# A change to a kernel

A Trainium2 kernel in raw Bass for eight cores. Each change is traced through the code before it is run; then its result is given, and at the end why.

## The reference

~~~python
import numpy as np
import jax
import jax.numpy as jnp
def _softmax(x, axis=-1):
    return jax.nn.softmax(x, axis=axis)
def _gelu(x):
    return jax.nn.gelu(x, approximate=True)
def _silu(x):
    return jax.nn.silu(x)
def _sigmoid(x):
    return jax.nn.sigmoid(x)
def _layernorm(x, axis=-1, eps=1e-05):
    m = jnp.mean(x, axis=axis, keepdims=True)
    v = jnp.var(x, axis=axis, keepdims=True)
    return (x - m) / jnp.sqrt(v + eps)
def _scatter_add(tgt, idx, src, axis=0):
    return tgt.at[idx].add(src)
def _segment_sum(src, seg, n):
    return jax.ops.segment_sum(src, seg, n)
kernel_name = 'mk_rec_standalone_d1_rec_r8_0b0195'
def setup_inputs(seed: int=0):
    np.random.seed(seed)
    _w = jnp.asarray
    def _rec_inputs():
        import jax
        import jax.numpy as jnp
        _rk = jax.random.key(seed)
        r_inputs = -0.000849101 + 1.0004 * jax.random.normal(jax.random.fold_in(_rk, 1), (512, 39, 16), jnp.float32)
        return r_inputs
    r_inputs = _rec_inputs()
    def _L0_rec_setup():
        import jax, jax.numpy as jnp
        import numpy as np
        B, F0, D = (256, 39, 16)
        CROSS = [128, 128, 128]
        key = jax.random.key(seed)
        k0, k1, k2, k3 = jax.random.split(key, 4)
        inputs = jax.random.normal(k0, (B, F0, D), dtype=jnp.float32)
        f0 = jax.random.normal(k1, (F0 * F0, CROSS[0]), dtype=jnp.float32) * 0.05
        f1 = jax.random.normal(k2, (CROSS[0] * F0, CROSS[1]), dtype=jnp.float32) * 0.05
        f2 = jax.random.normal(k3, (CROSS[1] * F0, CROSS[2]), dtype=jnp.float32) * 0.05
        return {'inputs': inputs, 'f0': f0, 'f1': f1, 'f2': f2}
    _L0_rec_all = _L0_rec_setup()
    _L0_rec_in = {k: v for k, v in _L0_rec_all.items() if k in ('f0', 'f1', 'f2')}
    del _L0_rec_all
    return {'r_inputs': r_inputs, 'L0_rec_f0': _L0_rec_in['f0'], 'L0_rec_f1': _L0_rec_in['f1'], 'L0_rec_f2': _L0_rec_in['f2']}
def reference(r_inputs, L0_rec_f0, L0_rec_f1, L0_rec_f2):
    import jax
    import jax.numpy as jnp
    def _L0_rec_ref(inputs, f0, f1, f2):
        import jax, jax.numpy as jnp
        import numpy as np
        B, F0, D = (256, 39, 16)
        CROSS = [128, 128, 128]
        filters = [f0, f1, f2]
        x0 = inputs
        xk = inputs
        outs = []
        for W in filters:
            b, f, d = x0.shape
            g = xk.shape[1]
            z = jnp.einsum('bfd,bgd->bfgd', x0, xk).reshape(b, f * g, d)
            cur = jnp.einsum('bpd,pm->bmd', z, W)
            outs.append(cur)
            xk = cur
        result = jnp.concatenate(outs, axis=1)
        return jnp.sum(result, axis=-1)
    y = _L0_rec_ref(r_inputs, L0_rec_f0, L0_rec_f1, L0_rec_f2)
    return y
_drawn_inputs = setup_inputs
def setup_inputs(seed=0):
    import zlib
    import numpy as np
    out = dict(_drawn_inputs(seed))
    spreads = {}
    factors = {}
    for name, (base, spread) in spreads.items():
        noise = np.random.default_rng([zlib.crc32(name.encode()), seed]).standard_normal(out[name].shape)
        drawn = base * np.exp(spread * noise) if base else spread * noise
        out[name] = jnp.asarray(drawn.astype(out[name].dtype))
    for name, factor in factors.items():
        out[name] = (out[name] * factor).astype(out[name].dtype)
    return out
~~~

## The kernel

This version passes the check below.

~~~python
from contextlib import ExitStack
import concourse.bass as bass
from concourse import mybir
ALU = mybir.AluOpType
ACT = mybir.ActivationFunctionType
F32 = mybir.dt.float32
F32R = mybir.dt.float32r
BF16 = mybir.dt.bfloat16
U8 = mybir.dt.uint8
AX_X = mybir.AxisListType.X
NCORES = 8
BATCH, F, D, M = 512, 39, 16, 128
B = BATCH // NCORES
N = B * D
P = 128
FULL = 6
PT = FULL + 1
RES = FULL
RES_ROW = 32
RES_TERMS = 3
RES_PAIRS = F * (F + 1) // 2 - FULL * P
RES_ROWS = (RES_TERMS - 1) * RES_ROW + RES_PAIRS
BW = N // 2
NB = N // BW
HEADS = 4
HW = N // HEADS
REST_ROW = 64
ROWS_HL = REST_ROW + F
SEL = (PT + 1) * P // 4
SEL_FIRST = 2
AT_FIRST = SEL_FIRST * P // 4
W0_PARTS = [(0, 1), (1, 2), (2, 4), (4, 7)]
TILE = 128
TILES = N // TILE
BT = TILE // D
F1 = F + 1
GF = 4
PIECES = [(f, min(GF, F - f)) for f in range(0, F, GF)]
NG = len(PIECES)
HALF = GF * M // 2
S_PARTS = [[(0, F1)]] * (TILES - 1) + [[(0, 8), (8, F1)]]
CHAINS = 2
KINDS = ["svsvsvsvvv"] * (TILES - 1) + ["ssvsvsvvvv"]
STEPS = [(j, i) for j in range(TILES) for i in range(NG)]
V_STEPS = [(j, i) for j, i in STEPS if KINDS[j][i] == "v"]
S_STEPS = [(j, i) for j, i in STEPS if KINDS[j][i] != "v"]
V_AT = {step: k for k, step in enumerate(V_STEPS)}
S_AT = {step: k for k, step in enumerate(S_STEPS)}
V_OF = [[i for i in range(NG) if KINDS[j][i] == "v"] for j in range(TILES)]
S_OF = [[i for i in range(NG) if KINDS[j][i] == "s"] for j in range(TILES)]
V_OPS = [sum(PIECES[i][1] for _, i in V_STEPS[:k]) for k in range(len(V_STEPS) + 1)]
RING = 3
W2_LOADS = [(i, min(i + 2, NG)) for i in range(0, NG, 2)]
WARM, WARM_GAP, WARM_COLS = 37, 6, 128
SHIFT_ORDER = [-1, 0, 1, 2, RES, 3, 4, 5]
L1_ORDER = [0, 1, 2, 3, 4, RES, 5]
SHIFTED = [(k, t) for k in range(NB) for t in SHIFT_ORDER]
SHIFT_AT = {item: u for u, item in enumerate(SHIFTED)}
AHEAD = 3
TWO_SHIFTS = [(0, 0), (0, 5)]
SEL_PARTS = [(-1, 0), (0, 1), (2, 4)]
SEL_BY_DVE = (1, 2)
SEL_BY_ACT = (4, PT)
SYM_AFTER = [[], [0], [1, 2]]
SPLIT = [(0, -1), (0, 0)]
X_PARTS = [(0, AT_FIRST + BW), (AT_FIRST + BW, SEL + N)]
X1L_AT = {(1, 1): 1}
Y1_AT = {(2, 1): 1}
SUM_AT = {(j + 1, 6): j for j in range(TILES - 2)}
STORE_AT = {(j + 1, 9): j for j in range(TILES - 2)}
QUADS = 4
QUAD_F = [[10, 10, 10, 9], [8, 9, 11, 11]]
QUAD_OF = [[quad for r in range(max(counts)) for quad in range(QUADS) if r < counts[quad]] for counts in QUAD_F]
BH = B // 2
ADDS = [[(g, g - 1) for g in range(1, len(groups))] for groups in S_OF]
A_TILES = [j for j in range(TILES) if "a" in KINDS[j]]
S_MAX = [max(len(groups) for groups in S_OF[i::2]) for i in range(2)]
def added_at(j, g):
    return max(k + 1 for k, add in enumerate(ADDS[j]) if g in add)
def rows_of(t):
    return RES_ROWS if t == RES else P
def pairs():
    four = [RES_PAIRS + 1 + (F - RES_PAIRS) * i // 11 for i in range(11)]
    partners = [[(f + s) % F for s in range(F // 2 + 1)] for f in range(F)]
    spare = [1 if f < RES_PAIRS else 0 if f in four else 2 for f in range(F)]
    for v in four:
        need = 4
        for s in range(F // 2, 0, -1):
            u = (v - s) % F
            if need and spare[u] and v in partners[u]:
                partners[u].remove(v)
                partners[v].append(u)
                spare[u] -= 1
                need -= 1
    left = [partners[f].pop() for f in range(RES_PAIRS)]
    base = [r % RES_ROW if r < RES_TERMS * RES_ROW and r % RES_ROW < RES_PAIRS else None for r in range(P)]
    others = [f for f in range(RES_PAIRS, F) for _ in range(4 if f in four else 3)]
    base = [others.pop(0) if f is None else f for f in base]
    chunks = [[partners[f].pop(0) for f in base] for _ in range(FULL)]
    copies = [left[r % RES_ROW] if r % RES_ROW < RES_PAIRS else None for r in range(RES_ROWS)]
    return base, chunks + [copies]
def cin(nc, xrows, xcols, xdiag, w0, w1, w2, y12t, y3):
    with ExitStack() as ctx:
        def sb(name, shape, dt=F32):
            return ctx.enter_context(nc.sbuf_tensor(name, shape, dt))
        def ps(name):
            return ctx.enter_context(nc.psum_tensor(name, [P, GF * M], F32))
        def sem(name):
            return ctx.enter_context(nc.semaphore(name))
        xrow = sb("xrow", [F, SEL + N])
        xhl = sb("xhl", [ROWS_HL, N], F32R)
        sel = sb("sel", [ROWS_HL, PT + 1, P], F32R)
        base = sb("base", [P, N])
        z = sb("z", [P, FULL, N])
        zres = sb("zres", [RES_ROWS, N], F32R)
        w0pair = sb("w0pair", [P, PT, 2, M])
        w0sym = sb("w0sym", [P, PT, M])
        w0res = sb("w0res", [RES_ROWS, M], F32R)
        w1raw = sb("w1raw", [P, F * M])
        w2raw = sb("w2raw", [P, F * M])
        w1h = sb("w1h", [P, F * M], F32R)
        w1l = sb("w1l", [P, F * M], F32R)
        x1h = sb("x1h", [P, N], F32R)
        x1l = sb("x1l", [P, N], F32R)
        xcol = sb("xcol", [P, TILES * F])
        acc = [sb(f"acc{i}", [P, CHAINS * M]) for i in range(2)]
        prod = [[sb(f"prod{i}_{g}", [P, GF * M]) for g in range(S_MAX[i])] for i in range(2)]
        first_group = sb("first_group", [P, GF * M])
        q = sb("q", [P, M])
        x2 = [sb(f"x2{i}", [P, M]) for i in range(2)]
        xd = sb("xd", [P, TILES * BT * F1])
        S = sb("S", [P, F1, B])
        y1 = sb("y1", [P, B])
        y3s = sb("y3s", [BH, 2, M])
        zeros = sb("zeros", [P, WARM_COLS], BF16)
        table = sb("table", [1, 8], BF16)
        vbank = [ps(f"vbank{i}") for i in range(RING)]
        sbank = [ps(f"sbank{i}") for i in range(RING)]
        l1bank = ps("l1bank")
        Sbank = ps("Sbank")
        Sbanks = [[l1bank if j in (0, 2) else Sbank, sbank[1]] for j in range(TILES)]
        y3bank = [l1bank, vbank[0]]
        l1out = [l1bank[:, :], Sbank[:, :]]
        shift_banks = [vbank[0], sbank[0], vbank[1], sbank[1], vbank[2], sbank[2]]
        zeros_ready = sem("zeros_ready")
        table_ready = sem("table_ready")
        x_loaded = [sem(f"x_loaded{i}") for i in range(len(X_PARTS))]
        gap_ready = sem("gap_ready")
        head_ready = sem("head_ready")
        rest_ready = sem("rest_ready")
        sel_ready = sem("sel_ready")
        sel_act_ready = sem("sel_act_ready")
        sel_dve_ready = sem("sel_dve_ready")
        half_full = sem("half_full")
        shift_full = sem("shift_full")
        base_ready = sem("base_ready")
        w0_loaded = [sem(f"w0_loaded{i}") for i in range(len(W0_PARTS))]
        w1_loaded = [sem(f"w1_loaded{i}") for i in range(NG)]
        w2_loaded = [sem(f"w2_loaded{i}") for i in range(len(W2_LOADS))]
        xcol_loaded = sem("xcol_loaded")
        xd_loaded = sem("xd_loaded")
        w0sym_ready = sem("w0sym_ready")
        w0res_ready = sem("w0res_ready")
        res_full = sem("res_full")
        res_head_ready = sem("res_head_ready")
        res_ready = sem("res_ready")
        z_ready = sem("z_ready")
        l1_done = sem("l1_done")
        x1h_ready = sem("x1h_ready")
        x1l_ready = sem("x1l_ready")
        l1_free = sem("l1_free")
        w1h_ready = sem("w1h_ready")
        w1l_ready = sem("w1l_ready")
        v_full = sem("v_full")
        v_ops = sem("v_ops")
        s_full = sem("s_full")
        s_done = sem("s_done")
        first_sum_ready = sem("first_sum_ready")
        fold_ready = sem("fold_ready")
        last_x2_ready = sem("last_x2_ready")
        adds_done = [sem(f"adds_done{j}") for j in range(TILES)]
        q_ready = sem("q_ready")
        x2_ready = sem("x2_ready")
        S_full = sem("S_full")
        S_stored = sem("S_stored")
        y3_full = [sem(f"y3_full{quad}") for quad in range(QUADS)]
        y3_first = sem("y3_first")
        y3_summed = sem("y3_summed")
        y_stored = sem("y_stored")
        def cols(f, n):
            return slice(f * M, (f + n) * M)
        def S_in(j, part):
            f0, f1 = S_PARTS[j][part]
            return Sbanks[j][part][:, 0:BT * (f1 - f0)].rearrange("p (b f) -> p f b", f=f1 - f0)
        def load_w1(engine, i):
            f, n = PIECES[i]
            engine.dma_start(w1raw[:, cols(f, n)], w1[:, cols(f, n)]).then_inc(w1_loaded[i], 16)
        def shift_bank(k, t):
            return shift_banks[SHIFT_AT[k, t] % len(shift_banks)]
        def split_bank(t, half):
            return (Sbank if t == 0 else l1bank) if half else shift_bank(0, t)
        def cols_of(k):
            return slice(k * BW, (k + 1) * BW)
        def x_in(c0, c1):
            at = AT_FIRST if c1 <= BW else SEL
            return xrow[:, at + c0:at + c1]
        def sel_in(t0, t1):
            at = 0 if t1 < SEL_FIRST else BW
            c0, c1 = (t0 + 1) * P // 4, (t1 + 1) * P // 4
            return xrow[:, at + c0:at + c1].bitcast(U8).rearrange("p (t r) -> p t r", r=P)
        def sel_out(row, t0, t1):
            return sel[row:row + F, t0 + 1:t1 + 1, :]
        block = ctx.enter_context(nc.Block())
        @block.sync
        def _(sp):
            c0, c1 = X_PARTS[0]
            sp.dma_start(xrow[:, c0:c1], xrows[:, c0:c1]).then_inc(x_loaded[0], 16)
            for part, (t0, t1) in enumerate(W0_PARTS):
                sp.dma_start(w0pair[:, t0:t1, :, :], w0[:, t0:t1, :, :]).then_inc(w0_loaded[part], 16)
            for i in range(NG):
                load_w1(sp, i)
            sp.dma_start(xcol[:, :], xcols[:, :]).then_inc(xcol_loaded, 16)
            sp.dma_start(xd[:, :], xdiag[:, :]).then_inc(xd_loaded, 16)
            for part, (i0, i1) in enumerate(W2_LOADS):
                at = slice(PIECES[i0][0] * M, sum(PIECES[i1 - 1]) * M)
                sp.dma_start(w2raw[:, at], w2[:, at]).then_inc(w2_loaded[part], 16)
            sp.wait_ge(l1_free, NB)
            sp.dma_start(y12t[0:M, :], y1[:, :]).then_inc(y_stored, 16)
            sp.wait_ge(y3_summed, QUADS - 1)
            sp.dma_start(y3[0:BH, :], y3s[:, 0, :]).then_inc(y_stored, 16)
            sp.wait_ge(S_stored, TILES - 1 + len(S_PARTS[-1]))
            sp.dma_start(y12t[M:2 * M, :], S[:, F, :]).then_inc(y_stored, 16)
            sp.wait_ge(y3_summed, 2 * (QUADS - 1))
            sp.dma_start(y3[BH:B, :], y3s[:, 1, :]).then_inc(y_stored, 16)
            sp.wait_ge(y_stored, 4 * 16)
        @block.tensor
        def _(pe):
            def shift(k, t):
                u = SHIFT_AT[k, t]
                if (k, t) in SPLIT:
                    pe.wait_ge(sel_ready, 2 * (SPLIT.index((k, t)) + 1))
                    for half in range(2):
                        at = slice(half * HW, (half + 1) * HW)
                        if t < 0:
                            pe.wait_ge(rest_ready, half + 1)
                        pe.matmul(split_bank(t, half)[:, at], sel[:, t + 1, :], xhl[:, at],
                                  start=True, stop=True).then_inc(shift_full if half else half_full, 1)
                    return
                if t < 0:
                    pe.wait_ge(rest_ready, (k + 1) * HEADS // NB)
                if k == 0 and t in [a for a, _ in SEL_PARTS]:
                    pe.wait_ge(sel_ready, 2 * ([a for a, _ in SEL_PARTS].index(t) + 1))
                if (k, t) == (0, SEL_BY_DVE[0]):
                    pe.wait_ge(sel_dve_ready, 2)
                if (k, t) == (0, RES):
                    pe.wait_ge(sel_act_ready, 2)
                if u >= len(shift_banks):
                    was = SHIFTED[u - len(shift_banks)]
                    if was[1] < 0:
                        pe.wait_ge(base_ready, was[0] + 2)
                    elif was[1] == RES:
                        pe.wait_ge(res_ready, was[0] + 1)
                    else:
                        pe.wait_ge(z_ready, was[0] * FULL + was[1] + 1)
                r = rows_of(max(t, 0))
                pe.matmul(shift_bank(k, t)[0:r, :], sel[:, t + 1, 0:r], xhl[:, cols_of(k)],
                          start=True, stop=True).then_inc(shift_full, 1)
            def layer1(k, t):
                if k == 0 and t in [a for a, _ in W0_PARTS]:
                    pe.wait_ge(w0sym_ready, [a for a, _ in W0_PARTS].index(t) + 1)
                if t == RES:
                    if k == 0:
                        pe.wait_ge(w0res_ready, 2)
                    pe.wait_ge(res_ready, k + 1)
                    pe.matmul(l1out[k], w0res[:, :], zres[:, cols_of(k)], start=False, stop=False)
                    return
                pe.wait_ge(z_ready, k * FULL + t + 1)
                mm = pe.matmul(l1out[k], w0sym[:, t, :], z[:, t, cols_of(k)],
                               start=(t == L1_ORDER[0]), stop=(t == L1_ORDER[-1]))
                if t == L1_ORDER[-1]:
                    mm.then_inc(l1_done, 1)
            def scores(j, i):
                f, n = PIECES[i]
                if KINDS[j][i] == "v":
                    k, bank, full = V_AT[j, i], vbank, v_full
                else:
                    k, bank, full = S_AT[j, i], sbank, s_full
                if j == 0:
                    pe.wait_ge(w1l_ready, i + 1)
                if i == 0 and j * TILE % BW == 0:
                    pe.wait_ge(x1l_ready, j * TILE // BW + 1)
                if k >= RING and KINDS[j][i] == "v":
                    pe.wait_ge(v_ops, V_OPS[k - RING + 1])
                elif k >= RING:
                    pe.wait_ge(s_done, k - RING + 1)
                out = bank[k % RING][:, 0:n * M]
                at = slice(j * TILE, (j + 1) * TILE)
                h, l = x1h[:, at], x1l[:, at]
                wh, wl = w1h[:, cols(f, n)], w1l[:, cols(f, n)]
                if i % 2 == 0:
                    pe.matmul(out, h, wh, start=True, stop=False)
                    pe.matmul(out, h, wl, start=False, stop=False)
                    pe.matmul(out, l, wh, start=False, stop=True).then_inc(full, 1)
                else:
                    pe.matmul(out, l, wh, start=True, stop=False)
                    pe.matmul(out, h, wh, start=False, stop=False)
                    pe.matmul(out, h, wl, start=False, stop=True).then_inc(full, 1)
            def sum_d(j):
                if j == TILES - 1:
                    pe.wait_ge(last_x2_ready, 1)
                else:
                    pe.wait_ge(x2_ready, j + 1)
                if j == 0:
                    pe.wait_ge(xd_loaded, 16)
                if j < 2:
                    pe.wait_ge(l1_free, j + 1)
                else:
                    pe.wait_ge(S_stored, j - 1 if j < 4 else j)
                x = xd[:, j * BT * F1:(j + 1) * BT * F1].rearrange("p (b f) -> p b f", f=F1)
                for part, (f0, f1) in enumerate(S_PARTS[j]):
                    pe.matmul(Sbanks[j][part][:, 0:BT * (f1 - f0)], x2[j % 2][:, :], x[:, :, f0:f1],
                              start=True, stop=True).then_inc(S_full, 1)
            def keep_warm(bank, n):
                for _ in range(n):
                    pe.matmul(bank[:, 0:WARM_COLS], zeros[:, 0:P], zeros[:, :], start=True, stop=True)
            def fields_to_y3(half):
                for part in range(len(W2_LOADS)):
                    pe.wait_ge(w2_loaded[part], 16)
                for f in range(F):
                    if half == 0 and f == 0:
                        pe.wait_ge(S_stored, TILES // 2)
                    if half == 1 and f in [f0 for f0, _ in S_PARTS[-1]]:
                        pe.wait_ge(S_stored, TILES + [f0 for f0, _ in S_PARTS[-1]].index(f))
                    quad = QUAD_OF[half][f]
                    last = f == F - 1 - QUAD_OF[half][::-1].index(quad)
                    mm = pe.matmul(y3bank[half][BH * quad:BH * (quad + 1), 0:M], S[:, f, half * BH:(half + 1) * BH],
                                   w2raw[:, cols(f, 1)], start=(f < QUADS), stop=last)
                    if last:
                        mm.then_inc(y3_full[quad], 1)
            pe.wait_ge(zeros_ready, 1)
            keep_warm(vbank[0], WARM)
            for item in SHIFTED[:AHEAD]:
                shift(*item)
            keep_warm(vbank[2], WARM_GAP)
            todo = SHIFTED[AHEAD:]
            for k in range(NB):
                for t in L1_ORDER:
                    layer1(k, t)
                    for _ in range(2 if (k, t) in TWO_SHIFTS else 1):
                        if todo:
                            shift(*todo.pop(0))
            for j, i in STEPS:
                scores(j, i)
                if (j, i) in SUM_AT:
                    sum_d(SUM_AT[j, i])
            sum_d(TILES - 2)
            fields_to_y3(0)
            pe.wait_ge(s_done, len(S_STEPS))
            sum_d(TILES - 1)
            fields_to_y3(1)
        @block.scalar
        def _(act):
            def head_w1(i):
                f, n = PIECES[i]
                act.wait_ge(w1_loaded[i], 16)
                act.activation(w1h[:, cols(f, n)], w1raw[:, cols(f, n)], ACT.Copy).then_inc(w1h_ready, 1)
            def head_x(part):
                at = slice(part * HW, (part + 1) * HW)
                act.activation(xhl[0:F, at], x_in(at.start, at.stop), ACT.Copy).then_inc(head_ready, 1)
            def copy_half_base(half):
                at = slice(half * HW, (half + 1) * HW)
                act.wait_ge(shift_full if half else half_full, 1)
                act.activation(base[:, at], split_bank(-1, half)[:, at], ACT.Copy).then_inc(base_ready, 1)
            def copy_base(k):
                act.wait_ge(shift_full, SHIFT_AT[k, -1] + 1)
                act.activation(base[:, cols_of(k)], shift_bank(k, -1)[:, :], ACT.Copy).then_inc(base_ready, 1)
            def head_res(k):
                act.wait_ge(res_full, k + 1)
                act.activation(zres[:, cols_of(k)], shift_bank(k, RES)[0:RES_ROWS, :], ACT.Copy).then_inc(res_head_ready, 1)
            def head_x1(k):
                act.wait_ge(l1_done, k + 1)
                act.activation(x1h[:, cols_of(k)], l1out[k], ACT.Copy).then_inc(x1h_ready, 1)
            def store_S(j):
                for part, (f0, f1) in enumerate(S_PARTS[j]):
                    act.wait_ge(S_full, j + part + 1)
                    act.activation(S[:, f0:f1, j * BT:(j + 1) * BT], S_in(j, part), ACT.Copy).then_inc(S_stored, 1)
            def first_y3(half):
                act.wait_ge(y3_full[0], half + 1)
                act.activation(y3s[:, half, :], y3bank[half][0:BH, 0:M], ACT.Copy).then_inc(y3_first, 1)
            def wait_until_free(j, g):
                if j >= 2 and g == len(S_OF[j - 2]) - 1:
                    act.wait_ge(x2_ready, j - 1)
                elif j >= 2 and g < len(S_OF[j - 2]):
                    act.wait_ge(adds_done[j - 2], added_at(j - 2, g))
            def scale(j, i):
                k = S_AT[j, i]
                f, n = PIECES[i]
                if KINDS[j][i] == "a":
                    if A_TILES.index(j):
                        act.wait_ge(first_sum_ready, A_TILES.index(j))
                    out = first_group
                else:
                    g = S_OF[j].index(i)
                    out = prod[j % 2][g]
                    wait_until_free(j, g)
                act.wait_ge(s_full, k + 1)
                for e in range(n):
                    op = act.activation(out[:, e * M:(e + 1) * M], sbank[k % RING][:, e * M:(e + 1) * M],
                                        ACT.Copy, scale=xcol[:, j * F + f + e:j * F + f + e + 1])
                op.then_inc(s_done, 1)
            c0, c1 = X_PARTS[1]
            act.dma_start(xrow[:, c0:c1], xrows[:, c0:c1]).then_inc(x_loaded[1], 16)
            act.wait_ge(zeros_ready, 1)
            act.activation(table[:, :], zeros[0:1, 0:8], ACT.Copy).then_inc(table_ready, 1)
            act.wait_ge(gap_ready, 1)
            act.wait_ge(x_loaded[0], 16)
            head_x(0)
            head_x(1)
            act.wait_ge(gap_ready, 2)
            act.wait_ge(x_loaded[1], 16)
            act.activation(sel_out(0, *SEL_BY_ACT), sel_in(*SEL_BY_ACT), ACT.Copy).then_inc(sel_act_ready, 1)
            copy_half_base(0)
            copy_half_base(1)
            act.activation(sel_out(REST_ROW, *SEL_BY_ACT), sel_in(*SEL_BY_ACT), ACT.Copy).then_inc(sel_act_ready, 1)
            act.wait_ge(x_loaded[1], 16)
            head_x(2)
            head_x(3)
            head_w1(0)
            head_res(0)
            head_w1(1)
            head_w1(2)
            copy_base(1)
            for i in range(3, 6):
                head_w1(i)
            head_x1(0)
            head_res(1)
            for i in range(6, NG):
                head_w1(i)
            head_x1(1)
            act.wait_ge(xcol_loaded, 16)
            for j, i in STEPS:
                if KINDS[j][i] != "v":
                    scale(j, i)
                if (j, i) in STORE_AT:
                    store_S(STORE_AT[j, i])
            store_S(TILES - 2)
            first_y3(0)
            store_S(TILES - 1)
            first_y3(1)
        @block.vector
        def _(dve):
            def rest_x(part):
                at = slice(part * HW, (part + 1) * HW)
                dve.wait_ge(head_ready, part + 1)
                dve.tensor_tensor(xhl[REST_ROW:ROWS_HL, at], x_in(at.start, at.stop), xhl[0:F, at].bitcast(F32),
                                  ALU.subtract).then_inc(rest_ready, 1)
            def products(k, t):
                r = rows_of(t)
                if k and t == 0:
                    dve.wait_ge(base_ready, 3)
                dve.wait_ge(shift_full, SHIFT_AT[k, t] + 1)
                dve.tensor_tensor(z[0:r, t, cols_of(k)], shift_bank(k, t)[0:r, :], base[0:r, cols_of(k)],
                                  ALU.mult).then_inc(z_ready, 1)
            def half_product(half):
                at = slice(half * HW, (half + 1) * HW)
                dve.wait_ge(base_ready, half + 1)
                if half:
                    dve.wait_ge(shift_full, SHIFT_AT[0, 0] + 1)
                else:
                    dve.wait_ge(half_full, 2)
                op = dve.tensor_tensor(z[:, 0, at], split_bank(0, half)[:, at], base[:, at], ALU.mult)
                if half:
                    op.then_inc(z_ready, 1)
            def res_product(k):
                dve.wait_ge(shift_full, SHIFT_AT[k, RES] + 1)
                bank = shift_bank(k, RES)[0:RES_ROWS, :]
                dve.tensor_tensor(bank, bank, base[0:RES_ROWS, cols_of(k)], ALU.mult).then_inc(res_full, 1)
            def res_rest(k):
                dve.wait_ge(res_head_ready, k + 1)
                out = zres[RES_ROW:RES_ROW + RES_PAIRS, cols_of(k)]
                dve.tensor_tensor(out, shift_bank(k, RES)[RES_ROW:RES_ROW + RES_PAIRS, :], out.bitcast(F32),
                                  ALU.subtract).then_inc(res_ready, 1)
            def rest_x1(k):
                dve.wait_ge(x1h_ready, k + 1)
                dve.tensor_tensor(x1l[:, cols_of(k)], l1out[k], x1h[:, cols_of(k)].bitcast(F32),
                                  ALU.subtract).then_inc(x1l_ready, 1)
            def sum_y1(k):
                at = slice(k * BW // D, (k + 1) * BW // D)
                dve.tensor_reduce(y1[:, at], l1out[k].rearrange("p (b d) -> p b d", d=D),
                                  AX_X, ALU.add).then_inc(l1_free, 1)
            def sum_y3(half):
                for quad in range(1, QUADS):
                    dve.wait_ge(y3_full[quad], half + 1)
                    if quad == 1:
                        dve.wait_ge(y3_first, half + 1)
                    else:
                        dve.wait_ge(y3_summed, half * (QUADS - 1) + quad - 1)
                    dve.tensor_tensor(y3s[:, half, :], y3bank[half][BH * quad:BH * (quad + 1), 0:M], y3s[:, half, :],
                                      ALU.add).then_inc(y3_summed, 1)
            def scale_and_sum(j, i):
                k = V_AT[j, i]
                f, n = PIECES[i]
                if i == V_OF[j][0] and j >= 2:
                    dve.wait_ge(x2_ready, j - 1)
                if i == V_OF[j][0] and j in A_TILES:
                    dve.wait_ge(s_done, S_AT[j, KINDS[j].index("a")] + 1)
                    dve.tensor_tensor(acc[j % 2][:, :], first_group[:, 0:HALF], first_group[:, HALF:2 * HALF],
                                      ALU.add).then_inc(first_sum_ready, 1)
                dve.wait_ge(v_full, k + 1)
                for e in range(n):
                    a = acc[j % 2][:, e % CHAINS * M:(e % CHAINS + 1) * M]
                    x = xcol[:, j * F + f + e:j * F + f + e + 1]
                    src = vbank[k % RING][:, e * M:(e + 1) * M]
                    if i == V_OF[j][0] and e < CHAINS and j not in A_TILES:
                        op = dve.tensor_scalar(a, src, x, None, ALU.mult)
                    else:
                        if i == V_OF[j][0] and e < CHAINS:
                            dve.wait_ge(first_sum_ready, A_TILES.index(j) + 1)
                        else:
                            dve.wait_ge(v_ops, V_OPS[k] + e + 1 - CHAINS)
                        op = dve.scalar_tensor_tensor(a, src, x, a, ALU.mult, ALU.add)
                    op.then_inc(v_ops, 1)
            def fold_last():
                j = TILES - 1
                dve.wait_ge(v_ops, V_OPS[V_AT[j, V_OF[j][-1]] + 1])
                dve.wait_ge(S_full, j - 1)
                dve.tensor_tensor(x2[j % 2][:, :], acc[j % 2][:, 0:M], acc[j % 2][:, M:2 * M],
                                  ALU.add).then_inc(fold_ready, 1)
                dve.wait_ge(fold_ready, 1)
                dve.wait_ge(q_ready, 1)
                dve.tensor_tensor(x2[j % 2][:, :], x2[j % 2][:, :], q[:, :], ALU.add).then_inc(last_x2_ready, 1)
            dve.memset(xhl[F // 32 * 32:REST_ROW, :].bitcast(F32), 0.0).then_inc(gap_ready, 1)
            dve.memset(sel[F // 32 * 32:REST_ROW, :, :].bitcast(F32), 0.0).then_inc(gap_ready, 1)
            dve.wait_ge(x_loaded[0], 16)
            rest_x(0)
            rest_x(1)
            dve.wait_ge(gap_ready, 2)
            dve.wait_ge(x_loaded[1], 16)
            dve.tensor_copy(sel_out(0, *SEL_BY_DVE), sel_in(*SEL_BY_DVE)).then_inc(sel_dve_ready, 1)
            dve.tensor_copy(sel_out(REST_ROW, *SEL_BY_DVE), sel_in(*SEL_BY_DVE)).then_inc(sel_dve_ready, 1)
            half_product(0)
            half_product(1)
            products(0, 1)
            products(0, 2)
            res_product(0)
            products(0, 3)
            products(0, 4)
            res_rest(0)
            products(0, 5)
            for t in range(3):
                products(1, t)
            res_product(1)
            products(1, 3)
            res_rest(1)
            products(1, 4)
            products(1, 5)
            rest_x1(0)
            sum_y1(0)
            dve.wait_ge(xcol_loaded, 16)
            for j, i in STEPS:
                if KINDS[j][i] == "v":
                    scale_and_sum(j, i)
                if (j, i) in X1L_AT:
                    rest_x1(X1L_AT[j, i])
                if (j, i) in Y1_AT:
                    sum_y1(Y1_AT[j, i])
            fold_last()
            sum_y3(0)
            sum_y3(1)
        @block.gpsimd
        def _(pool):
            def symmetrise(part):
                t0, t1 = W0_PARTS[part]
                pool.wait_ge(w0_loaded[part], 16)
                pool.tensor_tensor(w0sym[:, t0:t1, :], w0pair[:, t0:t1, 0, :], w0pair[:, t0:t1, 1, :],
                                   ALU.add).then_inc(w0sym_ready, 1)
            def rest_w1(i):
                f, n = PIECES[i]
                pool.wait_ge(w1h_ready, i + 1)
                pool.tensor_tensor(w1l[:, cols(f, n)], w1raw[:, cols(f, n)], w1h[:, cols(f, n)].bitcast(F32),
                                   ALU.subtract).then_inc(w1l_ready, 1)
            def add(j, k):
                into, other = ADDS[j][k]
                pool.wait_ge(s_done, S_AT[j, S_OF[j][into]] + 1)
                if k:
                    pool.wait_ge(adds_done[j], k)
                p, o = prod[j % 2][into], prod[j % 2][other]
                pool.tensor_tensor(p[:, :], o[:, :], p[:, :], ALU.add).then_inc(adds_done[j], 1)
            def fold(j):
                adds = ADDS[j]
                p = prod[j % 2][adds[-1][0]]
                pool.wait_ge(adds_done[j], len(adds))
                pool.tensor_tensor(p[:, 0:HALF], p[:, 0:HALF], p[:, HALF:2 * HALF], ALU.add).then_inc(adds_done[j], 1)
                pool.wait_ge(adds_done[j], len(adds) + 1)
                if j == TILES - 1:
                    pool.tensor_tensor(q[:, :], p[:, 0:M], p[:, M:2 * M], ALU.add).then_inc(q_ready, 1)
                    return
                pool.wait_ge(v_ops, V_OPS[V_AT[j, V_OF[j][-1]] + 1])
                pool.tensor_tensor(p[:, 0:HALF], p[:, 0:HALF], acc[j % 2][:, :], ALU.add).then_inc(adds_done[j], 1)
                if j >= 2:
                    pool.wait_ge(S_full, j - 1)
                pool.wait_ge(adds_done[j], len(adds) + 2)
                pool.tensor_tensor(x2[j % 2][:, :], p[:, 0:M], p[:, M:2 * M], ALU.add).then_inc(x2_ready, 1)
            pool.memset(zeros[:, :], 0.0).then_inc(zeros_ready, 1)
            pool.wait_ge(gap_ready, 2)
            pool.wait_ge(x_loaded[0], 16)
            pool.wait_ge(zeros_ready, 1)
            for part, (t0, t1) in enumerate(SEL_PARTS):
                if t1 >= SEL_FIRST:
                    pool.wait_ge(x_loaded[1], 16)
                if part:
                    pool.wait_ge(sel_ready, 2 * part)
                if part > 1 and SYM_AFTER[part - 1]:
                    pool.wait_ge(w0sym_ready, 1)
                pool.tensor_copy(sel_out(0, t0, t1), sel_in(t0, t1)).then_inc(sel_ready, 1)
                pool.wait_ge(sel_ready, 2 * part + 1)
                pool.tensor_copy(sel_out(REST_ROW, t0, t1), sel_in(t0, t1)).then_inc(sel_ready, 1)
                if part:
                    pool.wait_ge(sel_ready, 2 * part + 2)
                    for k in SYM_AFTER[part]:
                        symmetrise(k)
            pool.wait_ge(x_loaded[1], 16)
            pool.wait_ge(head_ready, HEADS)
            pool.wait_ge(w0sym_ready, len(W0_PARTS) - 1)
            pool.tensor_tensor(xhl[REST_ROW:ROWS_HL, BW:N], x_in(BW, N), xhl[0:F, BW:N].bitcast(F32),
                               ALU.subtract).then_inc(rest_ready, HEADS // NB)
            pool.wait_ge(rest_ready, HEADS)
            symmetrise(len(W0_PARTS) - 1)
            pool.wait_ge(w0sym_ready, len(W0_PARTS))
            last = RES_ROWS - RES_PAIRS
            pool.tensor_copy(w0res[:, :], w0sym[0:RES_ROWS, RES, :]).then_inc(w0res_ready, 1)
            pool.wait_ge(w0res_ready, 1)
            pool.tensor_tensor(w0res[last:RES_ROWS, :], w0sym[last:RES_ROWS, RES, :], w0res[last:RES_ROWS, :].bitcast(F32),
                               ALU.subtract).then_inc(w0res_ready, 1)
            pool.wait_ge(w0res_ready, 2)
            for i in range(NG):
                rest_w1(i)
            for j in range(TILES):
                for k in range(len(ADDS[j])):
                    add(j, k)
                fold(j)
_INS = ["xrows", "xcols", "xdiag", "w0", "w1", "w2"]
def kernel(r_inputs, L0_rec_f0, L0_rec_f1, L0_rec_f2):
    import numpy as np
    import concourse.bacc as bacc
    from concourse.bass_utils import run_bass_kernel_spmd
    x_all = np.asarray(r_inputs)
    f0 = np.asarray(L0_rec_f0).reshape(F, F, M)
    w0 = np.zeros((2, PT, P, M), f0.dtype)
    base, chunks = pairs()
    selects = np.zeros((F, PT + 1, P), np.uint8)
    selects[base, 0, np.arange(P)] = 1
    for t, partners in enumerate(chunks):
        for r, (f, g) in enumerate(zip(base, partners)):
            if g is None:
                continue
            selects[g, t + 1, r] = 1
            w0[0, t, r] = f0[f, g]
            if f != g:
                w0[1, t, r] = f0[g, f]
    w0 = w0.transpose(2, 1, 0, 3)
    selects = selects.reshape(F, -1).view(f0.dtype)
    w1, w2 = (np.asarray(w).reshape(F, M, M).transpose(1, 0, 2).reshape(M, F * M) for w in (L0_rec_f1, L0_rec_f2))
    in_maps = []
    for core in range(NCORES):
        x = x_all[core * B:(core + 1) * B]
        rows = x.transpose(1, 0, 2).reshape(F, N)
        tiles = x.transpose(0, 2, 1).reshape(TILES, TILE, F)
        xcols = tiles.transpose(1, 0, 2).reshape(TILE, -1)
        diag = np.zeros((TILE, TILES, BT, F1), x.dtype)
        for b in range(BT):
            diag[b * D:(b + 1) * D, :, b, :F] = tiles[:, b * D:(b + 1) * D, :].transpose(1, 0, 2)
            diag[b * D:(b + 1) * D, :, b, F] = 1
        xrows = np.concatenate([selects[:, :AT_FIRST], rows[:, :BW], selects[:, AT_FIRST:], rows[:, BW:]], axis=1)
        arrays = (xrows, xcols, diag.reshape(TILE, -1), w0, w1, w2)
        in_maps.append({n: np.ascontiguousarray(a) for n, a in zip(_INS, arrays)})
    nc = bacc.Bacc("TRN2", target_bir_lowering=False)
    args = [nc.dram_tensor(n, a.shape, F32, kind="ExternalInput").ap() for n, a in in_maps[0].items()]
    y12t = nc.dram_tensor("y12t", (2 * M, B), F32, kind="ExternalOutput").ap()
    y3 = nc.dram_tensor("y3", (B, M), F32, kind="ExternalOutput").ap()
    cin(nc, *args, y12t, y3)
    r = run_bass_kernel_spmd(nc, in_maps, core_ids=list(range(NCORES)))
    out = []
    for res in r.results:
        out.append(np.concatenate([res["y12t"].T, res["y3"]], axis=1))
    return np.ascontiguousarray(np.concatenate(out, axis=0))
~~~

## The check

Each version is built for the chip and then run in the instruction-level simulator with its race detector on. The run must end, and the outputs must be finite and agree with the reference within bounds. A version can fail by a data race, a semaphore race, a deadlock, NaN or inf, wrong values, a read of memory that it has not written, or a refusal by the build. The simulator fills memory that was never written with NaN and refuses most reads of bytes that still belong to an earlier tile. The race detector takes semaphore waits and drains, with what follows from them, as order. Queue order serves between TensorE's matmuls and transposes, except in the row-tile case below; on another engine it does not order a compute instruction's write after an earlier compute instruction's read, whatever the distance. It also counts as data races, when nothing orders them, two engines on one PSUM bank and 32-partition quadrant, reads included; two matmuls from different row tiles of one tiling mode into one bank and quadrant; and two Pool instructions in which different Q7 cores both read or both write the same 16 partitions, the cores being counted from each operand's start partition. A wait on an engine's compute instruction covers its earlier compute instructions. Most reads of SBUF or PSUM bytes last written under another tensor's name are refused, padding included.

## Change 1, to the kernel above

~~~diff
--- before.py
+++ after.py
@@ -27,7 +27,7 @@
 REST_ROW = 64
 ROWS_HL = REST_ROW + F
 SEL = (PT + 1) * P // 4
-SEL_FIRST = 2
+SEL_FIRST = 1
 AT_FIRST = SEL_FIRST * P // 4
 W0_PARTS = [(0, 1), (1, 2), (2, 4), (4, 7)]
 TILE = 128
@@ -51,18 +51,16 @@
 V_OPS = [sum(PIECES[i][1] for _, i in V_STEPS[:k]) for k in range(len(V_STEPS) + 1)]
 RING = 3
 W2_LOADS = [(i, min(i + 2, NG)) for i in range(0, NG, 2)]
-WARM, WARM_GAP, WARM_COLS = 37, 6, 128
+WARM, WARM_GAP, WARM_COLS = 36, 5, 128
 SHIFT_ORDER = [-1, 0, 1, 2, RES, 3, 4, 5]
 L1_ORDER = [0, 1, 2, 3, 4, RES, 5]
-SHIFTED = [(k, t) for k in range(NB) for t in SHIFT_ORDER]
+SHIFTED = [(0, t) for t in SHIFT_ORDER[1:]] + [(1, t) for t in SHIFT_ORDER]
 SHIFT_AT = {item: u for u, item in enumerate(SHIFTED)}
-AHEAD = 3
+AHEAD = 2
 TWO_SHIFTS = [(0, 0), (0, 5)]
-SEL_PARTS = [(-1, 0), (0, 1), (2, 4)]
-SEL_BY_DVE = (1, 2)
+SEL_PARTS = [(0, 1), (1, 2), (2, 4)]
 SEL_BY_ACT = (4, PT)
 SYM_AFTER = [[], [0], [1, 2]]
-SPLIT = [(0, -1), (0, 0)]
 X_PARTS = [(0, AT_FIRST + BW), (AT_FIRST + BW, SEL + N)]
 X1L_AT = {(1, 1): 1}
 Y1_AT = {(2, 1): 1}
@@ -99,7 +97,7 @@
     chunks = [[partners[f].pop(0) for f in base] for _ in range(FULL)]
     copies = [left[r % RES_ROW] if r % RES_ROW < RES_PAIRS else None for r in range(RES_ROWS)]
     return base, chunks + [copies]
-def cin(nc, xrows, xcols, xdiag, w0, w1, w2, y12t, y3):
+def cin(nc, xrows, xbase, xcols, xdiag, w0, w1, w2, y12t, y3):
     with ExitStack() as ctx:
         def sb(name, shape, dt=F32):
             return ctx.enter_context(nc.sbuf_tensor(name, shape, dt))
@@ -150,9 +148,9 @@
         rest_ready = sem("rest_ready")
         sel_ready = sem("sel_ready")
         sel_act_ready = sem("sel_act_ready")
-        sel_dve_ready = sem("sel_dve_ready")
         half_full = sem("half_full")
         shift_full = sem("shift_full")
+        base_loaded = sem("base_loaded")
         base_ready = sem("base_ready")
         w0_loaded = [sem(f"w0_loaded{i}") for i in range(len(W0_PARTS))]
         w1_loaded = [sem(f"w1_loaded{i}") for i in range(NG)]
@@ -197,16 +195,17 @@
             engine.dma_start(w1raw[:, cols(f, n)], w1[:, cols(f, n)]).then_inc(w1_loaded[i], 16)
         def shift_bank(k, t):
             return shift_banks[SHIFT_AT[k, t] % len(shift_banks)]
-        def split_bank(t, half):
-            return (Sbank if t == 0 else l1bank) if half else shift_bank(0, t)
+        def split_bank(half):
+            return Sbank if half else shift_bank(0, 0)
         def cols_of(k):
             return slice(k * BW, (k + 1) * BW)
         def x_in(c0, c1):
             at = AT_FIRST if c1 <= BW else SEL
             return xrow[:, at + c0:at + c1]
         def sel_in(t0, t1):
-            at = 0 if t1 < SEL_FIRST else BW
-            c0, c1 = (t0 + 1) * P // 4, (t1 + 1) * P // 4
+            u0, u1 = (PT, PT + 1) if t0 < 0 else (t0, t1)
+            at = 0 if u1 <= SEL_FIRST else BW
+            c0, c1 = u0 * P // 4, u1 * P // 4
             return xrow[:, at + c0:at + c1].bitcast(U8).rearrange("p (t r) -> p t r", r=P)
         def sel_out(row, t0, t1):
             return sel[row:row + F, t0 + 1:t1 + 1, :]
@@ -237,27 +236,26 @@
         def _(pe):
             def shift(k, t):
                 u = SHIFT_AT[k, t]
-                if (k, t) in SPLIT:
-                    pe.wait_ge(sel_ready, 2 * (SPLIT.index((k, t)) + 1))
+                if (k, t) == (0, 0):
+                    pe.wait_ge(sel_ready, 2)
                     for half in range(2):
                         at = slice(half * HW, (half + 1) * HW)
-                        if t < 0:
-                            pe.wait_ge(rest_ready, half + 1)
-                        pe.matmul(split_bank(t, half)[:, at], sel[:, t + 1, :], xhl[:, at],
+                        pe.wait_ge(rest_ready, half + 1)
+                        pe.matmul(split_bank(half)[:, at], sel[:, t + 1, :], xhl[:, at],
                                   start=True, stop=True).then_inc(shift_full if half else half_full, 1)
                     return
                 if t < 0:
                     pe.wait_ge(rest_ready, (k + 1) * HEADS // NB)
                 if k == 0 and t in [a for a, _ in SEL_PARTS]:
                     pe.wait_ge(sel_ready, 2 * ([a for a, _ in SEL_PARTS].index(t) + 1))
-                if (k, t) == (0, SEL_BY_DVE[0]):
-                    pe.wait_ge(sel_dve_ready, 2)
+                if (k, t) == (1, -1):
+                    pe.wait_ge(sel_act_ready, 4)
                 if (k, t) == (0, RES):
                     pe.wait_ge(sel_act_ready, 2)
                 if u >= len(shift_banks):
                     was = SHIFTED[u - len(shift_banks)]
                     if was[1] < 0:
-                        pe.wait_ge(base_ready, was[0] + 2)
+                        pe.wait_ge(base_ready, 1)
                     elif was[1] == RES:
                         pe.wait_ge(res_ready, was[0] + 1)
                     else:
@@ -367,10 +365,6 @@
             def head_x(part):
                 at = slice(part * HW, (part + 1) * HW)
                 act.activation(xhl[0:F, at], x_in(at.start, at.stop), ACT.Copy).then_inc(head_ready, 1)
-            def copy_half_base(half):
-                at = slice(half * HW, (half + 1) * HW)
-                act.wait_ge(shift_full if half else half_full, 1)
-                act.activation(base[:, at], split_bank(-1, half)[:, at], ACT.Copy).then_inc(base_ready, 1)
             def copy_base(k):
                 act.wait_ge(shift_full, SHIFT_AT[k, -1] + 1)
                 act.activation(base[:, cols_of(k)], shift_bank(k, -1)[:, :], ACT.Copy).then_inc(base_ready, 1)
@@ -408,6 +402,7 @@
                     op = act.activation(out[:, e * M:(e + 1) * M], sbank[k % RING][:, e * M:(e + 1) * M],
                                         ACT.Copy, scale=xcol[:, j * F + f + e:j * F + f + e + 1])
                 op.then_inc(s_done, 1)
+            act.dma_start(base[:, 0:BW], xbase[:, :]).then_inc(base_loaded, 16)
             c0, c1 = X_PARTS[1]
             act.dma_start(xrow[:, c0:c1], xrows[:, c0:c1]).then_inc(x_loaded[1], 16)
             act.wait_ge(zeros_ready, 1)
@@ -419,9 +414,9 @@
             act.wait_ge(gap_ready, 2)
             act.wait_ge(x_loaded[1], 16)
             act.activation(sel_out(0, *SEL_BY_ACT), sel_in(*SEL_BY_ACT), ACT.Copy).then_inc(sel_act_ready, 1)
-            copy_half_base(0)
-            copy_half_base(1)
             act.activation(sel_out(REST_ROW, *SEL_BY_ACT), sel_in(*SEL_BY_ACT), ACT.Copy).then_inc(sel_act_ready, 1)
+            act.activation(sel_out(0, -1, 0), sel_in(-1, 0), ACT.Copy).then_inc(sel_act_ready, 1)
+            act.activation(sel_out(REST_ROW, -1, 0), sel_in(-1, 0), ACT.Copy).then_inc(sel_act_ready, 1)
             act.wait_ge(x_loaded[1], 16)
             head_x(2)
             head_x(3)
@@ -457,18 +452,18 @@
             def products(k, t):
                 r = rows_of(t)
                 if k and t == 0:
-                    dve.wait_ge(base_ready, 3)
+                    dve.wait_ge(base_ready, 1)
                 dve.wait_ge(shift_full, SHIFT_AT[k, t] + 1)
                 dve.tensor_tensor(z[0:r, t, cols_of(k)], shift_bank(k, t)[0:r, :], base[0:r, cols_of(k)],
                                   ALU.mult).then_inc(z_ready, 1)
             def half_product(half):
                 at = slice(half * HW, (half + 1) * HW)
-                dve.wait_ge(base_ready, half + 1)
                 if half:
                     dve.wait_ge(shift_full, SHIFT_AT[0, 0] + 1)
                 else:
-                    dve.wait_ge(half_full, 2)
-                op = dve.tensor_tensor(z[:, 0, at], split_bank(0, half)[:, at], base[:, at], ALU.mult)
+                    dve.wait_ge(base_loaded, 16)
+                    dve.wait_ge(half_full, 1)
+                op = dve.tensor_tensor(z[:, 0, at], split_bank(half)[:, at], base[:, at], ALU.mult)
                 if half:
                     op.then_inc(z_ready, 1)
             def res_product(k):
@@ -534,10 +529,6 @@
             dve.wait_ge(x_loaded[0], 16)
             rest_x(0)
             rest_x(1)
-            dve.wait_ge(gap_ready, 2)
-            dve.wait_ge(x_loaded[1], 16)
-            dve.tensor_copy(sel_out(0, *SEL_BY_DVE), sel_in(*SEL_BY_DVE)).then_inc(sel_dve_ready, 1)
-            dve.tensor_copy(sel_out(REST_ROW, *SEL_BY_DVE), sel_in(*SEL_BY_DVE)).then_inc(sel_dve_ready, 1)
             half_product(0)
             half_product(1)
             products(0, 1)
@@ -606,7 +597,7 @@
             pool.wait_ge(x_loaded[0], 16)
             pool.wait_ge(zeros_ready, 1)
             for part, (t0, t1) in enumerate(SEL_PARTS):
-                if t1 >= SEL_FIRST:
+                if t1 > SEL_FIRST:
                     pool.wait_ge(x_loaded[1], 16)
                 if part:
                     pool.wait_ge(sel_ready, 2 * part)
@@ -639,7 +630,7 @@
                 for k in range(len(ADDS[j])):
                     add(j, k)
                 fold(j)
-_INS = ["xrows", "xcols", "xdiag", "w0", "w1", "w2"]
+_INS = ["xrows", "xbase", "xcols", "xdiag", "w0", "w1", "w2"]
 def kernel(r_inputs, L0_rec_f0, L0_rec_f1, L0_rec_f2):
     import numpy as np
     import concourse.bacc as bacc
@@ -659,7 +650,7 @@
             if f != g:
                 w0[1, t, r] = f0[g, f]
     w0 = w0.transpose(2, 1, 0, 3)
-    selects = selects.reshape(F, -1).view(f0.dtype)
+    selects = np.roll(selects, -1, axis=1).reshape(F, -1).view(f0.dtype)
     w1, w2 = (np.asarray(w).reshape(F, M, M).transpose(1, 0, 2).reshape(M, F * M) for w in (L0_rec_f1, L0_rec_f2))
     in_maps = []
     for core in range(NCORES):
@@ -672,7 +663,7 @@
             diag[b * D:(b + 1) * D, :, b, :F] = tiles[:, b * D:(b + 1) * D, :].transpose(1, 0, 2)
             diag[b * D:(b + 1) * D, :, b, F] = 1
         xrows = np.concatenate([selects[:, :AT_FIRST], rows[:, :BW], selects[:, AT_FIRST:], rows[:, BW:]], axis=1)
-        arrays = (xrows, xcols, diag.reshape(TILE, -1), w0, w1, w2)
+        arrays = (xrows, rows[base, :BW], xcols, diag.reshape(TILE, -1), w0, w1, w2)
         in_maps.append({n: np.ascontiguousarray(a) for n, a in zip(_INS, arrays)})
     nc = bacc.Bacc("TRN2", target_bir_lowering=False)
     args = [nc.dram_tensor(n, a.shape, F32, kind="ExternalInput").ap() for n, a in in_maps[0].items()]
~~~

### Trace

1. Diff in order.
- `SEL_FIRST` 2→1, so AT_FIRST = 32. WARM is 36 and WARM_GAP is 5.
- `SHIFTED` loses (0,-1), AHEAD = 2, and `SEL_PARTS` is [(0,1),(1,2),(2,4)]. `SEL_BY_DVE` and `SPLIT` are gone.
- `cin` gains `xbase`. The semaphore `sel_dve_ready` is dropped and `base_loaded` is new.
- `split_bank(half)` uses vbank[0] and Sbank. `sel_in` is re-indexed, with the base selector in the last slot.
- PE: the first shift is (0,0), split in halves and waiting on `rest_ready`. (1,-1) waits on `sel_act_ready` 4. A base reuse waits on `base_ready` 1.
- ACT: `copy_half_base` is removed. A DMA into base[:, 0:512] and two selector copies are added.
- DVE: selector copies and two waits are removed; `half_product` waits on `base_loaded`.
- Pool: the condition on x_loaded[1] becomes `t1 > SEL_FIRST`.
- Host: `np.roll` of the selectors, a new array `rows[base, :BW]`, and a longer `_INS`.

2. Host layout. The rolled selectors put slot t at index t and base at index 7. xrow holds selector 0 at 0:32, x at 32:544, selectors 1..7 at 544:768 and the other x at 768:1280. `sel_in(0,1)` gives 0:32. `sel_in(1,2)` gives 512+32 = 544:576. `sel_in(-1,0)` gives 512+224 = 736:768. `x_in(0,256)` gives 32:288 and `x_in(512,1024)` gives 768:1280. Part 0 of the load is 0:544 and part 1 is 544:1280. Pool's (0,1) copy reads only part 0, and parts 1 and 2 wait for x_loaded[1]. The layout is consistent.

3. Operands. `xbase` is [128, 512] float32, and the destination base[:, 0:512] has the same shape. The argument order matches `_INS`. The ACT selector copies read U8 from partitions 0:39 and write rows 0 and 64, the same form as the existing ones. Slot 0 of `sel` is now written by ACT after `act.wait_ge(gap_ready, 2)`, so the memset of rows 32:64 is ordered before it. (1,-1) waits on `sel_act_ready` 4, and ACT increments it exactly four times. No new tensor is placed in SBUF or PSUM.

4. Banks. u: (0,0)=0, (0,1)=1, (0,2)=2, (0,RES)=3, (0,3)=4, (0,4)=5, (0,5)=6, (1,-1)=7, (1,0)=8, (1,1)=9, (1,2)=10, (1,RES)=11, (1,3)=12, (1,4)=13, (1,5)=14. Reuse waits:
- u6 after (0,0): z_ready 1, incremented by the second half product, which covers the first.
- u7: z_ready 2. u8: z_ready 3. u9: res_ready 1.
- u10, u11, u12: z_ready 4, 5, 6.
- u13 after (1,-1): base_ready 1, the only increment, made by `copy_base(1)`.
- u14: z_ready 7.
Sbank takes half 1 of (0,0), and layer1(1,0) rewrites it after z_ready 7. The scores start after z_ready 12 and res_ready 2, so every shift bank has been read. No bank conflict appears.

5. Deadlock? After layer1(0,0) come (0,2) and (0,RES), then (0,3), (0,4), (0,5), (1,-1) and (1,0) after layer1(0,1), (0,2), (0,3), (0,4) and (0,RES). layer1(0,5) needs product (0,5), whose shift came two places earlier. Then (1,1) and (1,2) follow. layer1(1,0) needs base_ready 1: ACT reaches `copy_base(1)` after `head_res(0)`, and shift_full 8 comes from (1,-1). layer1(1,3) needs res_product(1), whose shift follows layer1(1,0). The last item, (1,5), is issued after layer1(1,3). Nothing waits in a circle.

6. DVE. `half_product(0)` waits on base_loaded 16 and half_full 1, which is incremented once. `half_product(1)` waits on shift_full 1. Later products and `res_product(0)` read base columns 0:512 behind the same load. The removed `gap_ready` and x_loaded[1] waits guarded only the removed selector copies, since DVE reads no other bytes of part 1.

7. Removed ACT block. `copy_half_base(0)` carried `act.wait_ge(half_full, 1)` and `copy_half_base(1)` carried `act.wait_ge(shift_full, 1)`. Did another part lean on them? Both stood before `head_x(2)` and `head_x(3)`. The semaphore `rest_ready` has two producers: DVE adds 1 in `rest_x(0)` and 1 in `rest_x(1)`, while Pool adds `HEADS // NB` = 2 after its subtraction of columns 512:1024. PE waits for 1 and then 2 before the halves of (0,0), meaning the two DVE increments.

8. Old order. PE waited rest_ready 1, then its matmul raised half_full. PE waited rest_ready 2, then its matmul raised shift_full. ACT waited for both, then ran `head_x(2)` and `head_x(3)`, bringing head_ready to 4. Pool's `wait_ge(head_ready, HEADS)` therefore put its +2 after both PE waits.

9. New order. ACT after `head_x(1)` does: gap_ready 2, x_loaded[1], four selector copies, `head_x(2)`, `head_x(3)`. None waits on PE, nor on DVE's rest_x. Can another Pool wait restore the order? Before its subtraction Pool waits on gap_ready 2 (the DVE memsets, ahead of rest_x), x_loaded[0] and [1], zeros_ready, its own sel_ready, w0_loaded, its own w0sym_ready 3, and head_ready 4. w0_loaded comes from SP DMAs that wait for nothing. None follows from `rest_x(0)`, `rest_x(1)` or a PE wait.

10. Consequence. If DVE is late in `rest_x(0)`, Pool's +2 takes rest_ready from 0 to 2 and satisfies both `pe.wait_ge(rest_ready, 1)` and the wait for 2. PE would then read xhl[64:103, 0:512] before DVE has written it. The typical timing probably has DVE first, since Pool has selector copies and three symmetrise steps to do. The order is nevertheless nowhere established: the Trainium skill's architecture overview says engines run in parallel and synchronise only through semaphores. Different increments can meet the same wait.

11. Other shared counts. sel_ready (Pool), sel_act_ready (ACT), base_ready (ACT), shift_full (PE) and head_ready (ACT) each have one producing engine. PE's rest_ready 4 before (1,-1) needs all increments, so it is sound.

12. Weighing. Layout, banks, values and progress hold. The fault is the ambiguous `rest_ready`: removing the ACT base copies also removed the chain from PE's waits to Pool's increment. It is present in the synchronisation graph whatever the timing, and it belongs to the first shift. The unordered xhl read is its consequence and could be named a data race instead, but the primary form is a wait that either engine's increments can meet. The forecast is a semaphore race.

Verdict before the run: it fails with a semaphore race (chance of passing: 5 in 100).

### Result

The version failed with a semaphore race.

~~~text
SemaphoreRace: Pool (I-1406) increments semaphore 106:rest_ready from 2 to 4 and is not ordered after PE (I-124)'s wait for it >= 1, which can be met by DVE (I-899) (incremented it to 1) and also by this update: on hardware the wait may pass after either.
~~~

## Trying a fix

Steps 7 to 10 found it: Pool's increment of `rest_ready` from 2 to 4 can meet PE's wait for 1, meant for DVE's increment in `rest_x(0)`. Pool must increment after both DVE increments; waiting for them before its subtraction supplies that for both PE waits.

~~~diff
--- before.py
+++ after.py
@@ -613,4 +613,5 @@
             pool.wait_ge(x_loaded[1], 16)
             pool.wait_ge(head_ready, HEADS)
+            pool.wait_ge(rest_ready, HEADS // NB)
             pool.wait_ge(w0sym_ready, len(W0_PARTS) - 1)
             pool.tensor_tensor(xhl[REST_ROW:ROWS_HL, BW:N], x_in(BW, N), xhl[0:F, BW:N].bitcast(F32),
~~~

Only DVE's two increments can meet Pool's new wait for 2, since Pool's own comes later. Its increment is then ordered after everything that PE's waits for 1 and 2 count. DVE needs only the memsets, the first load and ACT's first two heads, none of which waits for Pool's subtraction, so no circle forms. The total stays 4. The remaining risk is a second fault among the new base load, bank order or selector copies, where a recount finds none. Chance of passing: 91 in 100.

The patched version passed the check.

The run confirms the added order from DVE's increments to Pool's; the patched version was not run on a chip. It cures the fault and keeps the whole change, but gives up overlap between Pool's subtraction and DVE's `rest_x`, whose columns differ. "Pool must increment after both DVE increments" is too strong: with the shared semaphore, an increment after PE's two waits would serve, and a separate semaphore for Pool's increment would need neither.

## Why change 1 failed

A wait for at least a count must not be open to another engine's increment that is ordered neither after the wait nor after the increments it counted. The message gives the first half, and the patched run bears out the second. Before the change, `copy_half_base` put `head_x(2)` and `head_x(3)`, and so Pool's increment, after PE's waits.

On a chip, Pool's +2 could release PE before `rest_x` has written `xhl[REST_ROW:ROWS_HL, at]`, giving wrong scores (not run). The architecture page says engines synchronise only through semaphores. In the simulated run DVE came first.

The trace in hindsight. The forecast before the first run was right, and by the real cause. Steps 7 to 9 decided it: they listed the lost waits, rebuilt the old chain and found no replacement. Recounted: u7 = (1,-1), u13 = (1,4), u14 = (1,5), four `sel_act_ready` increments, a selector slice of 736:768 and `head_ready` 4 all hold. The failing run settles step 10's doubt about which engine comes first in simulation: DVE had made its increments. The patched version keeps the layout, bank and progress parts of steps 2 to 6, which supports them under the checker.

To carry over. When a block is removed from one engine's stream, list its waits and check every semaphore with more than one producer: an increment that those waits placed after a wait that does not count it, or after the increments that the wait counts, may have lost that order. Here it was Pool's increment of `rest_ready`, which DVE also raises.
